# A change to a kernel

A Trainium2 kernel in raw Bass. Each change is traced through the code before it is run; then its result is given, and at the end why.

## The inputs

From the reference program:

~~~python
kernel_name = 'mk_seq_preln_d4_jaxref_r8_15c01c'
~~~

The reference program's inputs, by name, type and shape:

~~~text
L0_attn_x: float32 [8, 512, 128]
L0_attn_norm_w: float32 [128]
L0_attn_in_proj_w: float32 [512, 128]
L0_attn_out_proj_w: float32 [128, 256]
L0_attn_conv_w_f: float32 [256, 1, 4]
L0_attn_conv_b_f: float32 [256]
L0_attn_xproj_w_f: float32 [40, 256]
L0_attn_dtproj_w_f: float32 [256, 8]
L0_attn_dtproj_b_f: float32 [256]
L0_attn_A_log_f: float32 [256, 16]
L0_attn_D_f: float32 [256]
L0_attn_conv_w_b: float32 [256, 1, 4]
L0_attn_conv_b_b: float32 [256]
L0_attn_xproj_w_b: float32 [40, 256]
L0_attn_dtproj_w_b: float32 [256, 8]
L0_attn_dtproj_b_b: float32 [256]
L0_attn_A_log_b: float32 [256, 16]
L0_attn_D_b: float32 [256]
L0_ffn_gate_w: float32 [16, 128]
L0_ffn_gate_b: float32 [16]
L0_ffn_We1: float32 [16, 128, 64]
L0_ffn_be1: float32 [16, 64]
L0_ffn_We2: float32 [16, 64, 128]
L0_ffn_be2: float32 [16, 128]
L0_ffn_We3: float32 [16, 128, 64]
L0_ffn_be3: float32 [16, 64]
L0_ffn_ws1: float32 [128, 128]
L0_ffn_bs1: float32 [128]
L0_ffn_ws2: float32 [128, 128]
L0_ffn_bs2: float32 [128]
L0_ffn_ws3: float32 [128, 128]
L0_ffn_bs3: float32 [128]
L1_attn_Wq: float32 [128, 1024]
L1_attn_Wk: float32 [128, 1024]
L1_attn_Wv: float32 [128, 1024]
L1_attn_Wo: float32 [1024, 128]
L1_attn_rel_bias_table: float32 [32, 16]
L1_ffn_W: float32 [128, 128]
L1_ffn_b: float32 [128]
L1_ffn_R: float32 [8, 128]
L1_ffn_A: float32 [8, 16, 128]
L1_ffn_B: float32 [8, 128, 16]
L2_attn_W_qkv: float32 [384, 128]
L2_attn_W_o: float32 [128, 128]
L2_ffn_Wq: float32 [128, 128]
L2_ffn_bq: float32 [128]
L2_ffn_Wk: float32 [128, 128]
L2_ffn_bk: float32 [128]
L2_ffn_Wv: float32 [128, 128]
L2_ffn_bv: float32 [128]
L2_ffn_Wo: float32 [128, 128]
L2_ffn_bo: float32 [128]
L2_ffn_Wg: float32 [128, 8]
L2_ffn_bg: float32 [8]
L2_ffn_W1: float32 [8, 128, 512]
L2_ffn_b1: float32 [8, 512]
L2_ffn_W2: float32 [8, 512, 128]
L2_ffn_b2: float32 [8, 128]
L2_ffn_g1: float32 [128]
L2_ffn_be1: float32 [128]
L2_ffn_g2: float32 [128]
L2_ffn_be2: float32 [128]
L3_attn_W_qkv: float32 [384, 128]
L3_attn_W_o: float32 [128, 128]
L3_attn_W_LTM: float32 [16, 8, 8]
L3_attn_V_gs: float32 [16]
L3_attn_V_T0: float32 [16]
L3_attn_beta_tau: float32 [16]
L3_attn_beta_gm: float32 [16]
L3_attn_C_ch: float32 [16]
L3_attn_gamma: float32 [16]
L3_attn_alpha_ppd: float32 [1]
L3_attn_IC_threshold: float32 [1]
L3_ffn_Wg: float32 [8, 128]
L3_ffn_W1: float32 [8, 256, 128]
L3_ffn_b1: float32 [8, 256]
L3_ffn_A1: float32 [8, 16, 128]
L3_ffn_B1: float32 [8, 256, 16]
L3_ffn_W2: float32 [8, 128, 256]
L3_ffn_b2: float32 [8, 128]
L3_ffn_A2: float32 [8, 16, 256]
L3_ffn_B2: float32 [8, 128, 16]
L3_ffn_W3: float32 [8, 256, 128]
L3_ffn_b3: float32 [8, 256]
L3_ffn_A3: float32 [8, 16, 128]
L3_ffn_B3: float32 [8, 256, 16]
~~~

## The kernel

This version passes the check below. Parts that the changes do not touch are left out, as marked.

~~~python
from contextlib import ExitStack
import numpy as np
import concourse.bass as bass
from concourse import mybir
ALU = mybir.AluOpType
ACT = mybir.ActivationFunctionType
F32 = mybir.dt.float32
BF16 = mybir.dt.bfloat16
AX = mybir.AxisListType
P = 128
D = 128
SEQ = 512
# ... lines 13 to 16 left out
ND = DI // P
NS = 16
# ... lines 19 to 24 left out
HD = 8
# ... lines 26 to 36 left out
class Chain:
    def __init__(self, eng, sem):
        self.eng, self.sem, self.n = eng, sem, 0
    def __call__(self, ins):
        self.n += 1
        ins.then_inc(self.sem, 1)
# ... lines 43 to 45 left out
def bass_mk_seq(nc, x, cols_f, cols_b, ends, wf, wb, lora, lora_cols, onehot, table, out):
# ... lines 47 to 51 left out
    def W(name, p=P):
        o, n = cols_f[name]
        return WF[0:p, o:o + n]
    def WBF(name, p=P):
        o, n = cols_b[name]
        return WB[0:p, o:o + n]
    X = sbt(top, "X", [P, NJ, D])
    XIN = sbt(top, "XIN", [P, NJ, D])
    XN = sbt(top, "XN", [P, NJ, D])
    XT = sbt(top, "XT", [P, SEQ])
# ... lines 62 to 69 left out
    PS = [BANKS[:, i, :] for i in range(8)]
    ident = W("ident")
    ident_b = WBF("ident_b")
    c_dram = nc.dram_tensor("c_rows", [2, NS, SEQ], F32, kind="Internal").ap()
    bias_dram = nc.dram_tensor("bias_line", [H, 1024], F32, kind="Internal").ap()
    tiles = "p (j d) -> p j d"
    stale = []
    prefix = [""]
    class Stage:
        def __init__(self, name, last=False, at_end=lambda sp: None):
            self.name, self.last, self.at_end = prefix[0] + name, last, at_end
            self.ctx, self.sem_ctx, self.sems = ExitStack(), ExitStack(), []
        def __enter__(self):
            return self
        def sb(self, name, shape, dt=F32, scope=None):
            return sbt(scope or self.ctx, f"{self.name}_{name}", shape, dt)
        def sem(self, name):
            s = self.sem_ctx.enter_context(nc.semaphore(f"{self.name}_{name}"))
            self.sems.append(s)
            return s
        def __exit__(self, failed, *_):
            if failed:
                return
# ... lines 93 to 99 stand in the diff
        @block.sync
        def _(sp):
            first(sp)
# ... lines 103 to 108 stand in the diff
        stale.clear()
    def bc(ap, shape):
        return ap.to_broadcast(shape)
    def norm_tiles(st, tag, src, dst, dst_t, rms=False, gain_t=None, gain=None, shift=None, extra=None,
                   transposed=True, beside=lambda sp: None):
# ... lines 114 to 116 left out
        sq = XT if rms else None
        HALF = SEQ // 2
        with nc.Block() as block:
            clear_stale(block, beside)
            @block.gpsimd
            def _(pool):
                pool.wait_ge(shifted, 1)
                nc.gpsimd.tensor_tensor(rstd[:, :], rstd[:, :], W("minus_half")[:, 0:NJ], ALU.pow).then_inc(rooted, 1)
            @block.vector
            def _(dve):
# ... lines 127 to 142 left out
                for j in range(NJ):
                    if rms:
                        ins = nc.vector.tensor_scalar(dst[:, j, :], src[:, j, :], rstd[:, j:j + 1], None, ALU.mult)
                    else:
                        ins = nc.vector.tensor_scalar(dst[:, j, :], src[:, j, :], mv[:, j, 0:1], rstd[:, j:j + 1],
                                                      ALU.subtract, ALU.mult)
                    if gain is None:
                        ins.then_inc(normed, 1)
                if gain is not None:
                    link(ins)
                    link(nc.vector.tensor_tensor(dst[:, :, :], dst[:, :, :], bc(gain.unsqueeze(1), [P, NJ, D]), ALU.mult))
                    nc.vector.tensor_tensor(dst[:, :, :], dst[:, :, :], bc(shift.unsqueeze(1), [P, NJ, D]),
# ... lines 155 to 164 left out
            if transposed:
                @block.tensor
                def _(pe):
                    for j in range(NJ):
                        pe.wait_ge(normed, j + 1)
                        bank = PS[7] if j * P < HALF else PS[6]
                        nc.tensor.transpose(bank[:, j * P:(j + 1) * P], dst[:, j, :], ident).then_inc(turned, 1)
                @block.scalar
                def _(act):
                    act.wait_ge(turned, NJ // 2)
                    if gain_t is not None:
                        nc.scalar.activation(dst_t[:, 0:HALF], PS[7][:, 0:HALF], ACT.Copy, scale=gain_t)
                    else:
                        nc.scalar.copy(dst_t[:, 0:HALF], PS[7][:, 0:HALF])
        release_stale()
    def top2_mask(link, s, mask, E, big1, big2, rank):
# ... lines 181 to 183 left out
        other = bc(s.unsqueeze(2), [P, NJ, E, E])
        own = bc(s.unsqueeze(3), [P, NJ, E, E])
        tri = WBF(f"tri{E}").rearrange("p (g o) -> p g o", g=E)
        nc.vector.tensor_tensor(a, other, own, ALU.is_gt)
        link(nc.vector.tensor_tensor(b, other, own, ALU.is_equal))
        link(nc.vector.tensor_tensor(b, b, bc(tri.unsqueeze(1), [P, NJ, E, E]), ALU.mult))
# ... lines 190 to 192 left out
    def gates(st, src_t, w_gate, E, comb, comb_t, bias=None, grouped_bias=None, eps=None, tag="", home=None):
# ... lines 194 to 209 left out
        def exponents(act):
            act.wait_ge(shifted, 1)
            nc.scalar.activation(ex[:, :, :], lg[:, :, :], ACT.Exp).then_inc(exped, 1)
# ... lines 213 to 215 left out
        def weights(dve, beside=lambda i: None):
# ... lines 217 to 270 left out
    def head8_attention(st, parts, vals, causal, O):
# ... lines 272 to 308 left out
        with nc.Block() as block:
# ... lines 310 to 385 left out
            def _(act):
# ... lines 387 to 390 left out
                for s in range(N + LAG + 6):
# ... lines 392 to 403 left out
                    if 0 <= i < N:
# ... lines 405 to 408 left out
                        nc.scalar.activation(prob[:, i % PR, lo:hi], bank("T", i), ACT.Exp).then_inc(exped, 1)
            if causal:
                @block.gpsimd
                def _(pool):
                    for i in range(N):
                        lo = span("T", i)[0]
                        diagonal = prob[:, i % PR, lo:lo + P]
                        pool.wait_ge(exped, i + 1)
                        nc.gpsimd.affine_select(diagonal, diagonal, [[1, P]], ALU.is_ge, 0.0, base=0,
                                                channel_multiplier=-1).then_inc(kept, 1)
            @block.vector
            def _(dve):
# ... lines 421 to 423 left out
                for s in range(N + LAG + 9):
                    if s < N:
# ... lines 426 to 434 left out
                        else:
                            V.tensor_reduce(nmax[:, j, h:h + 1], bank("S", s), AX.X, ALU.max, negate=True).then_inc(maxed, 1)
                        if s % PER == PER - 1:
                            dve.wait_ge(maxed, s + 1)
                            m = nmax[:, :, GH * g:GH * (g + 1)]
                            for lvl in range(3):
                                p = part[:, :, GH * g:GH * (g + 1), SK + lvl]
                                ins = V.tensor_copy(p, m)
# ... lines 443 to 445 left out
                            ins.then_inc(split, 1)
# ... lines 447 to 459 left out
        def sb(self, name, shape, dt=F32, scope=None):
            return self.st.sb(name, shape, dt, scope=scope or self.scope)
# ... lines 462 to 466 left out
    def norm_parts(st, tag, src, dst, small, at, dst_t=None, banks=None, rms=False, sq=None, gain_t=None, gain=None,
# ... lines 468 to 476 left out
        def vector(dve):
# ... lines 478 to 498 left out
            for j in range(NJ):
                if rms:
                    ins = V.tensor_scalar(dst[:, j, :], src[:, j, :], s_rstd[:, j:j + 1], None, ALU.mult)
                else:
                    ins = V.tensor_scalar(dst[:, j, :], src[:, j, :], s_mv[:, j, 0:1], s_rstd[:, j:j + 1],
                                          ALU.subtract, ALU.mult)
                if gain is None:
                    ins.then_inc(normed, 1)
            if gain is not None:
                link(ins)
                link(V.tensor_tensor(dst[:, :, :], dst[:, :, :], bc(gain.unsqueeze(1), [P, NJ, D]), ALU.mult))
                V.tensor_tensor(dst[:, :, :], dst[:, :, :], bc(shift.unsqueeze(1), [P, NJ, D]), ALU.add).then_inc(normed, NJ)
# ... lines 511 to 517 left out
        def tensor(pe):
# ... lines 519 to 521 left out
            for j in range(NJ):
                pe.wait_ge(normed, j + 1)
                bank = banks[0] if j * P < HALF else banks[1]
                nc.tensor.transpose(bank[:, j * P:(j + 1) * P], dst[:, j, :], ident).then_inc(turned, 1)
        def scalar(act):
# ... lines 527 to 530 left out
            if gain_t is not None:
                nc.scalar.activation(dst_t[:, 0:HALF], banks[0][:, 0:HALF], ACT.Copy, scale=gain_t).then_inc(ready, 1)
            else:
                nc.scalar.copy(dst_t[:, 0:HALF], banks[0][:, 0:HALF]).then_inc(ready, 1)
        pieces = Pieces()
        pieces.gpsimd, pieces.vector, pieces.tensor, pieces.scalar = gpsimd, vector, tensor, scalar
# ... lines 537 to 545 stand in the diff
        delta = st.sb("delta", [P, 2, ND, SEQ])
        du = st.sb("du", [P, 2, ND, SEQ])
        bcs = st.sb("bcs", [96, 2, SEQ], BF16)
        ysum = du[:, 0, :, :]
        short = ExitStack()
        xi = st.sb("xi", [P, 2, ND, SEQ + PAD], scope=short)
        rem = st.sb("rem", [96, SEQ], scope=short)
        soft = st.sb("soft", [P, 2, ND, SEQ], scope=short)
        XR = soft[:, 0, 0, :].rearrange(tiles, j=NJ)
# ... lines 555 to 562 stand in the diff
                           gain_t=W("norm_w"), after=(outer.normed, NJ))
        pr, zr, conv, conved = st.sem("projected"), st.sem("padded"), st.sem("conv"), st.sem("conved")
        zed, xid, rch, silu, kept = (st.sem(n) for n in ("zed", "xid", "reversed", "silu", "residual"))
        xpd, xpb, sc, dtd, dpr = (st.sem(n) for n in ("xp_dt", "xp_bc", "bc_chain", "dt_moved", "delta_ps"))
        ab, ex, ln_, wch, dd = (st.sem(n) for n in ("abs", "exp", "ln", "soft_chain", "delta_done"))
        relued, crows, cput = (st.sem(n) for n in ("relued", "c_rows", "c_put"))
# ... lines 569 to 582 stand in the diff
                    sp.wait_ge(dd, 2)
                if m >= RC:
                    sp.wait_ge(rd, m - RC + 1)
                row = c_dram[d, n:n + 1, :]
                src = bass.AP(row.tensor, row.offset, [[0, P], [1, SEQ]])
                sp.dma_start(c_all[:, m % RC, :], src).then_inc(c_ld[m % RC], 16)
        def tensor(pe):
            yield from inner.tensor(pe)
            yield PRE
# ... lines 592 to 595 left out
            for d in range(2):
# ... lines 597 to 600 left out
                else:
                    pe.wait_ge(relued, 1)
                for t in range(ND):
                    pe.wait_ge(silu, d * ND + t + 1)
                    last = nc.tensor.matmul(PS[2][0:DTR, :], W("xp_dt")[:, (d * ND + t) * DTR:(d * ND + t + 1) * DTR],
                                            xc[:, d, t, :], start=(t == 0), stop=(t == ND - 1))
                last.then_inc(xpd, 1)
                for t in range(ND):
                    last = nc.tensor.matmul(PS[d][0:96, :], W("xp_bc")[:, (d * ND + t) * 96:(d * ND + t + 1) * 96],
                                            xc[:, d, t, :], start=(t == 0), stop=(t == ND - 1))
# ... lines 611 to 613 left out
                for t in range(ND):
                    i = d * ND + t
                    last = nc.tensor.matmul(PS[2 + t][:, :], W("dt_T", DTR + 1)[:, i * P:(i + 1) * P],
# ... lines 617 to 646 stand in the diff
                                            W("out_T")[:, t * D:(t + 1) * D], start=(t == 0), stop=(t == ND - 1))
            last.then_inc(outp, 1)
        def scalar(act):
# ... lines 650 to 652 left out
            def bc_rows(d):
                act.wait_ge(xpb, d + 1)
                nc.scalar.copy(rows_bc[:, d, :], PS[d][0:2 * NS, :]).then_inc(crows, 1)
            def off_bank(d):
                act.wait_ge(dpr, d + 1)
                nc.scalar.activation(soft[:, d, :, :], BANKS[:, 2:4, :], ACT.Abs).then_inc(ab, 1)
                nc.scalar.activation(delta[:, d, :, :], BANKS[:, 2:4, :], ACT.Relu).then_inc(relued, 1)
            yield from inner.scalar(act)
            yield PRE + 0.8
# ... lines 662 to 664 left out
            for t in range(ND):
                act.wait_ge(pr, ND + t + 1)
                nc.scalar.activation(zs[:, t, :], PS[ND + t][:, :], ACT.Silu).then_inc(zed, 1)
            for d in range(2):
                yield 24.0 + 8.0 * d
                for t in range(ND):
                    act.wait_ge(conved, d * ND + t + 1)
                    nc.scalar.activation(xc[:, d, t, :], xc[:, d, t, :], ACT.Silu).then_inc(silu, 1)
# ... lines 673 to 682 left out
            for d in range(2):
                act.wait_ge(ab, d + 1)
                nc.scalar.activation(du[:, d, :, :], soft[:, d, :, :], ACT.Exp, scale=-1.0).then_inc(ex, 1)
            for d in range(2):
# ... lines 687 to 703 stand in the diff
            yield PRE
            nc.gpsimd.memset(xi[:, :, :, 0:PAD], 0.0).then_inc(zr, 1)
            nc.gpsimd.memset(dts[:, :, :], 1.0).then_inc(zr, 1)
# ... lines 707 to 709 left out
                nc.gpsimd.tensor_copy(xi[:, 1, t, PAD:], xi[:, 0, t, SEQ + PAD - 1:PAD - 1:-1]).then_inc(rch, 1)
            for d in range(2):
                yield SCAN - 1.0 + 2.0 * d
# ... lines 713 to 723 stand in the diff
            yield from inner.vector(dve)
            V.tensor_tensor(XIN[:, :, :], XIN[:, :, :], XNM[:, :, :], ALU.add).then_inc(kept, 1)
            link = Chain(dve, conv)
            for i in range(2 * ND):
# ... lines 728 to 736 left out
                cv = xc[:, d, t, :]
                link(V.tensor_scalar(cv, xi[:, d, t, 0:SEQ], cw[:, 0:1], W("conv_b")[:, i:i + 1], ALU.mult, ALU.add))
                for k in range(1, KC):
                    if k == 2:
                        yield 17.6 + 3.2 * i
                    ins = V.scalar_tensor_tensor(cv, xi[:, d, t, k:k + SEQ], cw[:, k:k + 1], cv, ALU.mult, ALU.add)
                    if k < KC - 1:
                        link(ins)
                ins.then_inc(conved, 1)
            link = Chain(dve, sc)
            for d in range(2):
# ... lines 748 to 751 left out
                link(V.tensor_copy(bcs[:, d, :], src[0:96, :]))
                link(V.tensor_tensor(rem[:, :], src[0:96, :], bcs[:, d, :], ALU.subtract))
                V.tensor_copy(bcs[32:64, d, :], rem[32:64, :])
                link(V.tensor_copy(bcs[64:96, d, :], rem[64:96, :]))
                link(V.tensor_tensor(rem[64:96, :], rem[64:96, :], bcs[64:96, d, :], ALU.subtract))
                link(V.tensor_copy(bcs[64:96, d, :], rem[64:96, :]))
            link = Chain(dve, wch)
            for d in range(2):
# ... lines 760 to 762 left out
                link(V.tensor_scalar(low, du[:, d, :, :], 1.0, -1.0, ALU.add, ALU.add))
                link(V.tensor_tensor(low, du[:, d, :, :], low, ALU.subtract))
            for d in range(2):
                yield 46.0 + 1.5 * d
                dve.wait_ge(ln_, d + 1)
                dve.wait_ge(relued, d + 1)
# ... lines 769 to 811 stand in the diff
                dve.wait_ge(*after)
            V.tensor_tensor(X[:, :, :], XIN[:, :, :], OUT.rearrange(tiles, j=NJ), ALU.add)
        pieces = Pieces()
# ... lines 815 to 817 left out
    def experts_parts(st, tag, gate, ready, w_up, w_gate, b_up, b_gate, w_down, b_down, E, tiles_per, comb, comb_t, acc, at, step):
# ... lines 819 to 831 left out
        def tensor(pe):
# ... lines 833 to 858 left out
            for i in range(n):
                yield at + 0.2 + step * i
                last = nc.tensor.matmul(place("up", i), w_up[:, i * P:(i + 1) * P], XT[:, :], start=True, stop=True)
                if both:
                    last.then_inc(hid, 1)
                    last = nc.tensor.matmul(place("gate", i), w_gate[:, i * P:(i + 1) * P], XT[:, :], start=True, stop=True)
                last.then_inc(hid, 1)
                if i >= 1:
                    yield at + 0.2 + step * (i + 0.5)
# ... lines 868 to 870 left out
            yield at + 0.2 + step * n
# ... lines 872 to 878 left out
        def scalar(act):
            yield at + 2.5
            gate.exponents(act)
            for i in range(n):
                yield at + 0.2 + step * i + 1.0
# ... lines 884 to 930 left out
    def memory_parts(st, ready, acc, sq, at):
# ... lines 932 to 935 left out
        STEP = 3.2
# ... lines 937 to 949 left out
        reps, q_up, vd, hd, sd, gd, summed, yev, dn, added = (
            st.sem(f"mem_{n}") for n in ("reps", "q_up", "vd", "hd", "sd", "gd", "summed", "yev", "dn", "added"))
        VB, KB, QB, SUM = PS[4], PS[5], PS[6], PS[7]
# ... lines 953 to 956 left out
        def tensor(pe):
# ... lines 958 to 1004 left out
            pe.wait_ge(yev, 1)
# ... lines 1006 to 1008 left out
        def scalar(act):
# ... lines 1010 to 1030 left out
            for g in range(NG):
# ... lines 1032 to 1035 left out
                nc.scalar.activation(vrc[:, g % 2, :], VB, ACT.Copy, scale=W("coef")[:, g:g + 1]).then_inc(vd, 1)
            yield G0 + STEP * NG + 1.0
            act.wait_ge(summed, NG)
            nc.scalar.copy(yt[:, :], SUM).then_inc(yev, 1)
        def vector(dve):
# ... lines 1041 to 1072 left out
            for lvl in range(3):
                if lvl:
                    yield at + 9.5 + 1.5 * lvl
                ins = V.tensor_copy(part(1, lvl), values(1))
# ... lines 1077 to 1079 left out
            ins.then_inc(kn, 1)
# ... lines 1081 to 1100 left out
            V.tensor_tensor(acc[:, :, :], acc[:, :, :], VB.rearrange(tiles, j=NJ), ALU.add).then_inc(added, 1)
# ... lines 1102 to 1104 left out
    def last_layers(st, freed):
# ... lines 1106 to 1137 left out
        def vector(dve):
# ... lines 1139 to 1142 left out
            nc.vector.tensor_tensor(XO[:, :, :], X[:, :, :], XN[:, :, :], ALU.add).then_inc(freed, 1)
# ... lines 1144 to 1156 left out
    with Stage("init", last=True) as st:
# ... lines 1158 to 1167 left out
        with nc.Block() as block:
            @block.sync
            def _(sp):
                at = 0
                for end, sem in zip(ends, (ld_fold, ld_first, ld_rest)):
                    step = -(-(end - at) // 4)
                    for c in range(at, end, step):
                        sp.dma_start(WF[:, c:min(c + step, end)], wf[:, c:min(c + step, end)]).then_inc(sem, 16)
# ... lines 1176 to 1199 left out
            def _(pe):
                pe.wait_ge(ld_x, 48)
                for i in range(2):
                    nc.tensor.matmul(PS[6 + i][0:H, :], TB[:, :], OH[:, i * 512:(i + 1) * 512],
                                     start=True, stop=True).then_inc(line, 1)
                for i, (a, b, w) in enumerate(jobs()):
                    if i >= 4:
                        pe.wait_ge(folded, i - 3)
                    nc.tensor.matmul(PS[i % 4][:, 0:w.shape[1]], a, b, start=True, stop=True).then_inc(fold, 1)
            @block.vector
            def _(dve):
                link = Chain(dve, ch)
                V = nc.vector
                for i in range(2):
                    dve.wait_ge(line, i + 1)
                    V.tensor_copy(LN[:, i * 512:(i + 1) * 512], PS[6 + i][0:H, :]).then_inc(lined, 1)
                dve.wait_ge(ld_fold, 64)
                for i, (a, b, w) in enumerate(jobs()):
                    dve.wait_ge(fold, i + 1)
                    V.tensor_tensor(w, w, PS[i % 4][:, 0:w.shape[1]], ALU.add).then_inc(folded, 1)
                dve.wait_ge(ach, 1)
                link(V.tensor_scalar(W("A"), W("A"), -1.0, None, ALU.mult))
            @block.scalar
            def _(act):
                act.wait_ge(ld_fold, 64)
                nc.scalar.activation(W("A"), W("A"), ACT.Exp).then_inc(ach, 1)
        T = {n: st.sb(f"m_{n}", [P, NG]) for n in ("v", "a", "e", "l", "sp", "g", "t", "c", "u")}
        dv, da = st.sem("dv"), st.sem("da")
        with nc.Block() as block:
            @block.vector
            def _(dve):
                V = nc.vector
                n = [0]
                def link(ins):
                    ins.then_inc(dv, 1)
                    n[0] += 1
                    dve.wait_ge(dv, n[0])
# ... lines 1237 to 1245 left out
                link(V.tensor_tensor(t["sp"], t["l"], t["u"], ALU.add))
# ... lines 1247 to 1258 left out
            def _(act):
                t = {k: v[:, :] for k, v in T.items()}
                act.wait_ge(dv, 3)
                nc.scalar.activation(t["e"], t["a"], ACT.Exp, scale=-1.0).then_inc(da, 1)
                act.wait_ge(da, 1)
                nc.scalar.activation(t["l"], t["e"], ACT.Ln, bias=1.0).then_inc(da, 1)
                act.wait_ge(dv, 12)
                nc.scalar.activation(t["u"], t["v"], ACT.Exp, scale=-1.0).then_inc(da, 1)
                nc.scalar.activation(W("ret"), t["c"], ACT.Exp, scale=-1.0).then_inc(da, 1)
                nc.scalar.activation(t["t"], t["t"], ACT.Tanh).then_inc(da, 1)
    def run(block, *streams, first=lambda sp: None):
        @block.sync
        def _(sp):
            first(sp)
            in_turn(*(p.sync(sp) for p in streams if "sync" in p.engines))
        @block.tensor
        def _(pe):
            in_turn(*(p.tensor(pe) for p in streams))
        @block.scalar
        def _(act):
            in_turn(*(p.scalar(act) for p in streams))
        @block.gpsimd
        def _(pool):
            in_turn(*(p.gpsimd(pool) for p in streams))
        @block.vector
        def _(dve):
            in_turn(*(p.vector(dve) for p in streams))
    with Stage("first", last=True) as st:
# ... lines 1287 to 1289 left out
    def layers(b, ahead):
        def load_next(sp):
            sp.wait_ge(x_free, 16)
            sp.sem_clear(x_free)
            sp.sem_clear(xin_ld)
# ... lines 1295 to 1301 stand in the diff
            cp3, cp3_t, left = st.sb("cp3", [P, NJ, 96], BF16), st.sb("cp3_t", [96, SEQ], BF16), st.sb("left", [P, NJ, E0])
            s1, s3 = st.sb("s1", [P, 2, SEQ]), st.sb("s3", [P, 2, SEQ])
# ... lines 1304 to 1309 left out
            with nc.Block() as block:
                @block.tensor
                def _(pe):
# ... lines 1313 to 1319 left out
                    for i, r in enumerate(order):
                        if i >= 2:
                            pe.wait_ge(acted, i - 1)
                        nc.tensor.matmul(PS[i % 2], W("We1")[:, r * P:(r + 1) * P], XT[:, :], start=True, stop=True)
                        nc.tensor.matmul(PS[2 + i % 2], W("We3")[:, r * P:(r + 1) * P], XT[:, :],
# ... lines 1325 to 1333 left out
                    for r in range(NP0 + 2):
                        if r < NP0:
                            if r >= 2:
                                pe.wait_ge(weighed, r - 1)
                            nc.tensor.matmul(PS[4 + r % 2], WBF("pick_e", 96)[:, r * P:(r + 1) * P], cp3_t[:, :],
# ... lines 1339 to 1348 left out
                def _(act):
                    gate.exponents(act)
                    for i, r in enumerate(order):
                        act.wait_ge(hid, i + 1)
                        if i >= 2:
                            act.wait_ge(multiplied, i - 1)
                        nc.scalar.activation(s1[:, i % 2, :], PS[i % 2], ACT.Silu, bias=W("be1")[:, r:r + 1])
                        nc.scalar.activation(s3[:, i % 2, :], PS[2 + i % 2], ACT.Identity,
                                             bias=W("be3")[:, r:r + 1]).then_inc(acted, 1)
                    act.wait_ge(parts_turned, 1)
                    nc.scalar.copy(cp3_t[:, :], PS[7].bitcast(BF16)[0:96, 0:SEQ]).then_inc(parts_moved, 1)
                    gate.move(act)
                @block.gpsimd
                def _(pool):
                    nc.gpsimd.memset(cp3[:, :, :], 0.0).then_inc(zeroed, 1)
                    for i, r in enumerate(order):
                        pool.wait_ge(acted, i + 1)
                        nc.gpsimd.tensor_tensor(g[:, r, :], s1[:, i % 2, :], s3[:, i % 2, :], ALU.mult).then_inc(multiplied, 1)
                @block.vector
                def _(dve):
# ... lines 1369 to 1375 left out
                    for lvl in range(3):
                        part = cp3[:, :, 32 * lvl:32 * lvl + E0]
                        ins = V.tensor_copy(part, src)
                        if lvl < 2:
                            link(ins)
                            link(V.tensor_tensor(left[:, :, :], src, part, ALU.subtract))
                            src = left[:, :, :]
                    ins.then_inc(parted, 1)
                    link = Chain(dve, ch)
                    link(V.tensor_tensor(X[:, :, :], X[:, :, :], bc(W("bs2").unsqueeze(1), [P, NJ, D]), ALU.add))
# ... lines 1386 to 1389 left out
                    dve.wait_ge(down, NP0 + 2)
                    V.tensor_tensor(X[:, :, :], X[:, :, :], PS[6].rearrange(tiles, j=NJ), ALU.add)
# ... lines 1392 to 1397 stand in the diff
            EXP, TURN = 2, 4
            MAKE_AT = {0: 0, 2: 1, 4: 2}
# ... lines 1400 to 1415 left out
            weighed, emptied, projected = (st.sem(n) for n in ("weighed", "emptied", "projected"))
# ... lines 1417 to 1430 left out
            with nc.Block() as block:
                @block.sync
                def _(sp):
                    for h in range(H):
                        if h >= 4:
                            sp.wait_ge(maxed, PAIR * (h // 2 - 1))
                        line = bias_dram[h:h + 1, :]
                        src = bass.AP(line.tensor, line.offset, [[1, P], [1, TW]])
                        sp.dma_start(toep[:, h % 4, :], src).then_inc(toep_ld[h % 4], 16)
                @block.tensor
                def _(pe):
# ... lines 1442 to 1445 left out
                    def make(r, i):
                        bank = ring(place["make", r, i])
                        if i < 2:
                            last = nc.tensor.matmul(bank, W(("Wq", "Wk")[i])[:, r * P:(r + 1) * P], XT[:, :],
                                                    start=True, stop=True)
                        else:
                            for j in range(NJ):
                                last = nc.tensor.matmul(bank[:, j * P:(j + 1) * P], XT[:, j * P:(j + 1) * P],
                                                        W("Wv")[:, r * P:(r + 1) * P], start=True, stop=True)
                        last.then_inc(filled, 1)
                    def project(p):
                        pe.wait_ge(emptied, p + 1)
# ... lines 1458 to 1464 left out
                    for s in range(LAST):
# ... lines 1466 to 1487 left out
                        if kt is not None and 0 <= w < NPAIR:
                            if kt == 0:
                                pe.wait_ge(freed, place["turn", PAIR * w + PAIR - 1] + 1)
                                pe.wait_ge(freed, place["make", w, 2] + 1)
                                if w:
                                    pe.wait_ge(emptied, w)
                            for a in range(2):
                                first = PAIR * (w % 2) + a
# ... lines 1496 to 1506 left out
                    for kt in (2, 3):
                        w = NPAIR - 1
                        for a in range(2):
                            first = PAIR * (w % 2) + a
# ... lines 1511 to 1517 left out
                def _(act):
# ... lines 1519 to 1530 left out
                    def empty(w):
# ... lines 1532 to 1534 left out
                        nc.scalar.copy(ot[:, w % 2, :].rearrange("p (j t) -> p j t", j=NJ)[:, :, ::-1],
                                       PS[5].rearrange("p (j t) -> p j t", j=NJ)).then_inc(emptied, 1)
                    move(0, 0)
                    move(0, 1)
                    for s in range(LAST):
                        e = s - EXP
                        if 0 <= e < U:
# ... lines 1542 to 1544 left out
                            nc.scalar.activation(prob[:, e % NP_, :], biased[:, e % NS_, :], ACT.Exp, bias=nmax[:, e:e + 1],
                                                 scale=-1.0, accum_out=den[:, e:e + 1]).then_inc(exped, 1)
# ... lines 1547 to 1584 left out
            norm_tiles(st, "ln", X, XN, XT)
# ... lines 1586 to 1591 left out
                def _(pe):
                    gate.products(pe)
                    for j in range(NJ):
                        last = nc.tensor.matmul(PS[0][:, j * P:(j + 1) * P], XT[:, j * P:(j + 1) * P], W("A1_T"),
                                                start=True, stop=True)
                    last.then_inc(low, 1)
                    for j in range(NJ):
                        nc.tensor.matmul(PS[2][:, j * P:(j + 1) * P], XT[:, j * P:(j + 1) * P], W("W_T"),
                                         start=(j == 0), stop=False, skip_group_check=True)
                    pe.wait_ge(gated, 1)
                    for j in range(NJ):
                        last = nc.tensor.transpose(PS[1][:, j * P:(j + 1) * P], gh[:, j, :], ident)
                    last.then_inc(tn, 1)
                    pe.wait_ge(ev, 1)
                    for j in range(NJ):
                        last = nc.tensor.matmul(PS[2][:, j * P:(j + 1) * P], gh_t[:, j * P:(j + 1) * P], W("B1"),
                                                start=False, stop=(j == NJ - 1), skip_group_check=True)
                    last.then_inc(dn, 1)
                @block.vector
                def _(dve):
                    for _ in gate.weights(dve):
                        pass
                    link = Chain(dve, ch)
                    dve.wait_ge(gate.combed, 1)
                    dve.wait_ge(low, 1)
                    for j in range(NJ):
                        last = nc.vector.tensor_tensor(
                            gh[:, j, :].rearrange("p (e r) -> p e r", r=R1),
                            PS[0][:, j * P:(j + 1) * P].rearrange("p (e r) -> p e r", r=R1),
                            bc(comb[:, j, :].unsqueeze(2), [P, E1, R1]), ALU.mult)
                    last.then_inc(gated, 1)
                    link(nc.vector.tensor_tensor(X[:, :, :], X[:, :, :], bc(W("b_1").unsqueeze(1), [P, NJ, D]), ALU.add))
                    dve.wait_ge(dn, 1)
                    nc.vector.tensor_tensor(X[:, :, :], X[:, :, :], PS[2][:, :].rearrange(tiles, j=NJ), ALU.add)
                @block.scalar
                def _(act):
                    gate.exponents(act)
                    act.wait_ge(tn, 1)
                    nc.scalar.copy(gh_t[:, :], PS[1][:, :]).then_inc(ev, 1)
        def rope_attention(st, w_qkv, bias, half, causal, O):
# ... lines 1632 to 1641 left out
            with nc.Block() as block:
                @block.gpsimd
                def _(pool):
                    nc.gpsimd.memset(vals[:, :, :, HD + 1:], 0.0)
                    nc.gpsimd.memset(vals[:, :, :, HD], 1.0)
                    for j in range(NJ if bias is not None else 0):
                        pool.wait_ge(vcp, j + 1)
                        nc.gpsimd.tensor_tensor(vals[:, j, :, 0:HD], vals[:, j, :, 0:HD],
                                                bias[:, 2 * D:3 * D].rearrange("p (h v) -> p h v", v=HD), ALU.add)
                    nc.gpsimd.memset(parts[0][:, :, SK:], 0.0)
                    nc.gpsimd.memset(parts[1][:, :, SK:SM], 1.0)
                    nc.gpsimd.memset(parts[1][:, :, SM:], 0.0)
                @block.tensor
                def _(pe):
                    for j in range(NJ):
                        nc.tensor.matmul(PS[j][:, 0:3 * D], XT[:, j * P:(j + 1) * P], w_qkv,
                                         start=True, stop=True).then_inc(pj, 1)
                @block.scalar
                def _(act):
                    for j in range(NJ):
                        act.wait_ge(pj, j + 1)
                        if bias is None:
                            nc.scalar.copy(qkv[:, j, :], PS[j][:, 0:2 * D]).then_inc(qcp, 1)
                        nc.scalar.copy(vals[:, j, :, 0:HD],
                                       PS[j][:, 2 * D:3 * D].rearrange("p (h v) -> p h v", v=HD)).then_inc(vcp, 1)
                    n = 0
                    for i in range(2):
                        for where in slots[i][:2]:
                            n += 1
                            act.wait_ge(split_off, n)
                            for w in where[1:]:
                                nc.scalar.copy(part[i][:, :, :, w * HD:(w + 1) * HD], part[i][:, :, :, where[0] * HD:(where[0] + 1) * HD])
                @block.vector
                def _(dve):
# ... lines 1676 to 1705 left out
                    for i in range(2):
                        flat = rot[:, :, i * D:(i + 1) * D].rearrange("p j (h f) -> p j h f", f=HD)
                        for lvl, where in enumerate(slots[i]):
                            first = part[i][:, :, :, where[0] * HD:(where[0] + 1) * HD]
# ... lines 1710 to 1713 left out
                            V.tensor_copy(first, flat).then_inc(split_off, 1)
# ... lines 1715 to 1719 left out
        def project_back(st, tag, O, w_o, add_to, bias=None):
# ... lines 1721 to 1724 left out
                def _(pe):
                    for j in range(NJ):
                        last = nc.tensor.transpose(PS[0][:, j * P:(j + 1) * P], O[:, j, :], ident)
                    last.then_inc(tn, 1)
                    pe.wait_ge(ev, 1)
                    for j in range(NJ):
                        last = nc.tensor.matmul(PS[1][:, j * P:(j + 1) * P], ot[:, j * P:(j + 1) * P], w_o,
                                                start=True, stop=True)
                    last.then_inc(dn, 1)
                @block.scalar
                def _(act):
                    act.wait_ge(tn, 1)
                    nc.scalar.copy(ot[:, :], PS[0][:, :]).then_inc(ev, 1)
                @block.vector
                def _(dve):
                    link = Chain(dve, ch)
                    if bias is not None:
                        link(nc.vector.tensor_tensor(add_to[:, :, :], add_to[:, :, :], bc(bias.unsqueeze(1), [P, NJ, D]), ALU.add))
                    dve.wait_ge(dn, 1)
                    nc.vector.tensor_tensor(add_to[:, :, :], add_to[:, :, :], PS[1][:, :].rearrange(tiles, j=NJ), ALU.add)
        with Stage("attn2") as st:
            norm_tiles(st, "ln", X, XN, XT)
# ... lines 1747 to 1750 left out
            norm_tiles(st, "ln", X, XN, XT)
# ... lines 1752 to 1756 left out
        def clear(sp):
            for stage in stale:
                for s in stage.sems:
                    sp.sem_clear(s)
# ... lines 1761 to 1771 left out
    with nc.Block() as block:
        @block.sync
        def _(sp):
            sp.wait_ge(x_free, 16)
            sp.sem_clear(x_free)
            sp.sem_clear(ld_rest)
    top.close()
def constants():
# ... lines 1780 to 1791 left out
    b["pick"] = np.tile(np.eye(2 * NS), (3, 1))
# ... lines 1793 to 1805 left out
def kernel(**inputs):
# ... lines 1807 to 1831 left out
    first = list(consts.items())
# ... lines 1833 to 1884 left out
~~~

## The check

Each version is built for the chip and then run in the instruction-level simulator with its race detector on. The run must end, and the outputs must be finite and agree with the reference within bounds. A version can fail by a data race, a semaphore race, a deadlock, NaN or inf, wrong values, a read of memory that it has not written, or a refusal by the build. The simulator fills memory that was never written with NaN and refuses most reads of bytes that still belong to an earlier tile.

## Change 1, to the kernel above

~~~diff
--- before.py
+++ after.py
@@ -93,7 +93,7 @@
             stale.append(self)
             if self.last:
                 with nc.Block() as block:
-                    clear_stale(block, self.at_end)
+                    clear_on_all(block, self.at_end)
                 release_stale()
             self.ctx.close()
     def clear_stale(block, first=lambda sp: None):
@@ -103,6 +103,29 @@
             for stage in stale:
                 for s in stage.sems:
                     sp.sem_clear(s)
+    def clear_on_all(block, first):
+        sems = [s for stage in stale for s in stage.sems]
+        @block.sync
+        def _(sp):
+            first(sp)
+            for s in sems[0::5]:
+                sp.sem_clear(s)
+        @block.tensor
+        def _(pe):
+            for s in sems[1::5]:
+                pe.sem_clear(s)
+        @block.scalar
+        def _(act):
+            for s in sems[2::5]:
+                act.sem_clear(s)
+        @block.gpsimd
+        def _(pool):
+            for s in sems[3::5]:
+                pool.sem_clear(s)
+        @block.vector
+        def _(dve):
+            for s in sems[4::5]:
+                dve.sem_clear(s)
     def release_stale():
         for stage in stale:
             stage.sem_ctx.close()
@@ -537,9 +560,9 @@
         pieces.normed, pieces.ready = normed, ready
         return pieces
     def mamba(st, after=None):
-        STEPS = 2 * NS
-        RD, RW, RC, AHEAD = 2, 4, 2, 4
-        PRE, SCAN, STEP = 13.5, 49.0, 3.6
+        STEPS = 2 * ND * NS
+        RD, RW, RC, AHEAD, FLUSH = 3, 8, 3, 5, 4
+        PRE, SCAN, STEP = 13.5, 49.0, 1.8
         TAIL = SCAN + STEP * STEPS
         zs = st.sb("zs", [P, ND, SEQ])
         xc = st.sb("xc", [P, 2, ND, SEQ])
@@ -555,8 +578,8 @@
         dts = st.sb("dts", [DTR + 1, 2, SEQ], scope=short)
         rows_bc = st.sb("rows_bc", [2 * NS, 2, SEQ], scope=short)
         short.close()
-        work = st.sb("work", [P, RW, ND, SEQ])
-        decay = st.sb("decay", [P, RD, ND, SEQ])
+        work = st.sb("work", [P, RW, SEQ])
+        decay = st.sb("decay", [P, RD, SEQ])
         c_all = st.sb("c_all", [P, RC, SEQ])
         outer = norm_parts(st, "outer", XIN, XNM, MSMALL, 0.0, after=(xin_ld, 16))
         inner = norm_parts(st, "inner", XNM, XR, MSMALL, 8.0, dst_t=XTM, banks=(PS[1], PS[0]), rms=True, sq=XTM,
@@ -569,14 +592,16 @@
         b_cast, dec, drv, scn, rd, acc = (st.sem(n) for n in ("b_cast", "dec", "drv", "scn", "multiplied", "acc"))
         yev, dud, emptied, ych, outp = (st.sem(n) for n in ("yev", "du_done", "emptied", "ych", "outp"))
         c_ld = [st.sem(f"c_ld{i}") for i in range(RC)]
-        DRIVE, SPREAD, OUT = PS[2], PS[3], PS[2]
+        DRIVE, SPREAD, SUM, OUT = (PS[1], PS[2]), PS[3], PS[0], PS[1]
+        def step(i):
+            return i // (ND * NS), i // NS % ND, i % NS
         def sync(sp):
             for d in range(2):
                 yield 33.0 + 8.0 * d
                 sp.wait_ge(crows, d + 1)
                 sp.dma_start(c_dram[d], rows_bc[NS:2 * NS, d, :]).then_inc(cput, 16)
             for m in range(STEPS):
-                d, n = m // NS, m % NS
+                d, _, n = step(m)
                 yield SCAN + STEP * (m - 2)
                 if m == 0:
                     sp.wait_ge(cput, 32)
@@ -617,30 +642,30 @@
                                             dts[:, d, :], start=True, stop=True)
                 last.then_inc(dpr, 1)
             for s in range(STEPS + AHEAD):
-                yield SCAN + STEP * s if s < STEPS else TAIL + 1.0 + s - STEPS
                 if s < STEPS:
-                    if s % NS == 0:
-                        pe.wait_ge(sc, 5 * (s // NS + 1))
+                    d, _, n = step(s)
+                    yield SCAN + STEP * s - 0.9
+                    if s % (ND * NS) == 0:
+                        pe.wait_ge(sc, 5 * (d + 1))
                     if s == 0:
                         pe.wait_ge(relued, 2)
                         pe.wait_ge(crows, 2)
                     else:
-                        pe.wait_ge(drv, ND * s)
-                    row = WBF("pick", 96)[:, s % NS:s % NS + 1]
-                    nc.tensor.matmul(SPREAD, bc(row, [96, P]), bcs[:, s // NS, :], start=True, stop=True).then_inc(b_cast, 1)
+                        pe.wait_ge(drv, s)
+                    row = WBF("pick", 96)[:, n:n + 1]
+                    nc.tensor.matmul(SPREAD, bc(row, [96, P]), bcs[:, d, :], start=True, stop=True).then_inc(b_cast, 1)
                 m = s - AHEAD
                 if m >= 0:
                     n = m % NS
+                    yield SCAN + STEP * s + 0.2
                     pe.wait_ge(rd, m + 1)
                     if m == 0:
                         pe.wait_ge(sc, 10)
-                    if m == NS:
-                        pe.wait_ge(emptied, 1)
-                    for t in range(ND):
-                        last = nc.tensor.matmul(PS[t][:, :], ident, work[:, m % RW, t, :], start=(n == 0), stop=(n == NS - 1))
-                    last.then_inc(acc, 1)
-            yield TAIL + 8.0
-            pe.wait_ge(yev, 1)
+                    if n == 0 and m:
+                        pe.wait_ge(emptied, m // NS)
+                    nc.tensor.matmul(SUM, ident, work[:, m % RW, :], start=(n == 0), stop=(n == NS - 1)).then_inc(acc, 1)
+            yield TAIL + STEP * (AHEAD + 1) + 4.0
+            pe.wait_ge(yev, ND)
             for j in range(NJ):
                 for t in range(ND):
                     last = nc.tensor.matmul(OUT[:, j * D:(j + 1) * D], ysum[:, t, j * P:(j + 1) * P],
@@ -687,17 +712,15 @@
                 act.wait_ge(ex, d + 1)
                 nc.scalar.activation(soft[:, d, :, :], du[:, d, :, :], ACT.Ln, bias=1.0).then_inc(ln_, 1)
             for m in range(STEPS):
-                d, n = m // NS, m % NS
+                d, t, n = step(m)
                 yield SCAN + STEP * (m - 1)
                 if m == 0:
                     act.wait_ge(dd, 2)
                     act.wait_ge(cput, 32)
                 if m >= RD:
-                    act.wait_ge(scn, ND * (m - RD + 1))
-                for t in range(ND):
-                    a = (d * ND + t) * NS + n
-                    nc.scalar.activation(decay[:, m % RD, t, :], delta[:, d, t, :], ACT.Exp,
-                                         scale=W("A")[:, a:a + 1]).then_inc(dec, 1)
+                    act.wait_ge(scn, m - RD + 1)
+                a = (d * ND + t) * NS + n
+                nc.scalar.activation(decay[:, m % RD, :], delta[:, d, t, :], ACT.Exp, scale=W("A")[:, a:a + 1]).then_inc(dec, 1)
         def gpsimd(pool):
             yield from outer.gpsimd(pool)
             yield from inner.gpsimd(pool)
@@ -713,11 +736,10 @@
                 pool.wait_ge(dd, d + 1)
                 nc.gpsimd.tensor_tensor(du[:, d, :, :], delta[:, d, :, :], xc[:, d, :, :], ALU.mult).then_inc(dud, 1)
             for m in range(STEPS):
-                yield SCAN + STEP * (m + 1)
-                pool.wait_ge(scn, ND * (m + 1))
+                yield SCAN + STEP * (m + 1) + 0.6
+                pool.wait_ge(scn, m + 1)
                 pool.wait_ge(c_ld[m % RC], 16 * (m // RC + 1))
-                nc.gpsimd.tensor_tensor(work[:, m % RW, :, :], work[:, m % RW, :, :],
-                                        bc(c_all[:, m % RC, :].unsqueeze(1), [P, ND, SEQ]), ALU.mult).then_inc(rd, 1)
+                nc.gpsimd.tensor_tensor(work[:, m % RW, :], work[:, m % RW, :], c_all[:, m % RC, :], ALU.mult).then_inc(rd, 1)
         def vector(dve):
             V = nc.vector
             yield from outer.vector(dve)
@@ -769,43 +791,44 @@
                 link(V.tensor_tensor(soft[:, d, :, :], soft[:, d, :, :], xi[:, d, :, 0:SEQ], ALU.add))
                 V.tensor_tensor(delta[:, d, :, :], delta[:, d, :, :], soft[:, d, :, :], ALU.add).then_inc(dd, 1)
             link = Chain(dve, ych)
-            for s in range(STEPS):
-                d = s // NS
-                for t in range(ND):
-                    i = ND * s + t
-                    yield SCAN + STEP * (s + t / ND) + 0.6
-                    if t == 0:
-                        dve.wait_ge(b_cast, s + 1)
-                        if s % NS == 0:
-                            dve.wait_ge(dud, d + 1)
-                        if s == 0:
-                            dve.wait_ge(relued, 2)
-                        if s >= RW:
-                            dve.wait_ge(acc, s - RW + 1)
-                    if i:
-                        dve.wait_ge(scn, i)
-                    V.tensor_tensor(DRIVE, SPREAD, du[:, d, t, :], ALU.mult).then_inc(drv, 1)
-                    dve.wait_ge(drv, i + 1)
-                    dve.wait_ge(dec, i + 1)
-                    V.tensor_tensor_scan(work[:, s % RW, t, :], decay[:, s % RD, t, :], DRIVE, 0.0,
+            def flush(q):
+                d, t = q // ND, q % ND
+                dve.wait_ge(acc, NS * (q + 1))
+                if d == 0:
+                    V.scalar_tensor_tensor(ysum[:, t, :], xc[:, 0, t, :], W("D")[:, t:t + 1], SUM,
+                                           ALU.mult, ALU.add).then_inc(emptied, 1)
+                    return
+                dve.wait_ge(emptied, q)
+                V.scalar_tensor_tensor(xc[:, 1, t, :], xc[:, 1, t, :], W("D")[:, ND + t:ND + t + 1], SUM,
+                                       ALU.mult, ALU.add).then_inc(emptied, 1)
+                dve.wait_ge(emptied, q + 1)
+                link(V.tensor_tensor(ysum[:, t, :], ysum[:, t, :], xc[:, 1, t, ::-1], ALU.add))
+                V.scalar_tensor_tensor(ysum[:, t, :], ysum[:, t, :], 0.5, zs[:, t, :], ALU.mult, ALU.mult).then_inc(yev, 1)
+            for s in range(STEPS + 1):
+                yield SCAN + STEP * s + 0.4
+                if s < STEPS:
+                    d, t, n = step(s)
+                    dve.wait_ge(b_cast, s + 1)
+                    if s % (ND * NS) == 0:
+                        dve.wait_ge(dud, d + 1)
+                    if s == 0:
+                        dve.wait_ge(relued, 2)
+                    if s >= 2:
+                        dve.wait_ge(scn, s - 1)
+                    V.tensor_tensor(DRIVE[s % 2], SPREAD, du[:, d, t, :], ALU.mult).then_inc(drv, 1)
+                m = s - 1
+                if m >= 0:
+                    dve.wait_ge(drv, m + 1)
+                    dve.wait_ge(dec, m + 1)
+                    if m >= RW:
+                        dve.wait_ge(acc, m - RW + 1)
+                    V.tensor_tensor_scan(work[:, m % RW, :], decay[:, m % RD, :], DRIVE[m % 2], 0.0,
                                          ALU.mult, ALU.add).then_inc(scn, 1)
-                if s == NS + 3:
-                    yield SCAN + STEP * (s + 1)
-                    dve.wait_ge(acc, NS)
-                    for t in range(ND):
-                        ins = V.scalar_tensor_tensor(ysum[:, t, :], xc[:, 0, t, :], W("D")[:, t:t + 1], PS[t][:, :],
-                                                     ALU.mult, ALU.add)
-                    ins.then_inc(emptied, 1)
-            yield TAIL + 5.0
-            dve.wait_ge(acc, STEPS)
-            dve.wait_ge(emptied, 1)
-            for t in range(ND):
-                link(V.scalar_tensor_tensor(xc[:, 1, t, :], xc[:, 1, t, :], W("D")[:, ND + t:ND + t + 1],
-                                            PS[t][:, :], ALU.mult, ALU.add))
-                link(V.tensor_tensor(ysum[:, t, :], ysum[:, t, :], xc[:, 1, t, ::-1], ALU.add))
-                ins = V.scalar_tensor_tensor(ysum[:, t, :], ysum[:, t, :], 0.5, zs[:, t, :], ALU.mult, ALU.mult)
-            ins.then_inc(yev, 1)
-            yield TAIL + 12.0
+                if s >= NS and s % NS == FLUSH:
+                    flush(s // NS - 1)
+            yield TAIL + STEP * (AHEAD + 1) + 1.0
+            flush(2 * ND - 1)
+            yield TAIL + STEP * (AHEAD + 1) + 8.0
             dve.wait_ge(outp, 1)
             dve.wait_ge(kept, 1)
             if after is not None:
@@ -1295,7 +1318,7 @@
             if ahead:
                 sp.dma_start(XIN[:, :, :], one(xs, b + 1)).then_inc(xin_ld, 16)
         with Stage("moe0") as st:
-            norm_tiles(st, "ln", X, XN, XT, beside=load_next)
+            norm_tiles(st, "ln", X, XN, XT)
             comb, comb_t = st.sb("comb", [P, NJ, E0]), st.sb("comb_t", [E0, SEQ])
             gate = gates(st, XT, W("gate_T"), E0, comb, comb_t, grouped_bias=W("gate_b"))
             NP0 = E0 * INTER // P
@@ -1392,6 +1415,7 @@
         with Stage("attn1") as st:
             def await_weights(sp):
                 sp.wait_ge(ld_rest, 64)
+                load_next(sp)
             norm_tiles(st, "ln", X, XN, XT, beside=await_weights)
             PAIR = 2 * NJ
             U, NPAIR = H * NJ, H // 2
~~~

### Trace

1. Hunks in order.
 - `Stage.__exit__` calls `clear_on_all(block, self.at_end)` instead of `clear_stale`.
 - The new `clear_on_all` splits the stale semaphores five ways over the engines; only sync runs `first(sp)`.
 - Mamba constants: STEPS goes from 32 to 64 (one step per direction, tile and state, ND=2), with RD=3, RW=8, RC=3, AHEAD=5, FLUSH=4, STEP 1.8.
 - `work` becomes [P,8,512] and `decay` [P,3,512]. `c_all` keeps its expression with RC=3, and `c_ld` gains one semaphore.
 - Banks: DRIVE=(PS1,PS2), SPREAD=PS3, SUM=PS0, OUT=PS1.
 - The sync, tensor, scalar, gpsimd and vector loops are re-indexed. `flush(q)` replaces the two old evacuations.
 - `load_next` moves from the norm of moe0 to the norm of attn1.

2. `clear_on_all`: does a clear meet a wait? It runs in its own `nc.Block()` after the stage's blocks, and its four new streams contain only clears. Each semaphore index falls in exactly one residue of 5, so none is cleared twice. The only other instruction there is `first(sp)`, the stage's `at_end`. If an `at_end` waited on a stale semaphore, another engine's clear would race with it. The printed Stage uses with `last=True` ("init", "first") leave the default; any other such use is in lines left out. Nothing printed makes this fail.

3. Space: `work` was 4·2·512·4 = 16384 bytes and is now 8·512·4 = 16384. `decay` goes from 8192 to 6144, and `c_all` from 4096 to 6144. The total is unchanged at 28672.

4. The three buffers lie over the closed `short` region, and `c_all` now begins 2048 bytes earlier. Taken in order, xi fills about 0–8.2K, rem to 10.2K, soft to 18.2K, dts to 22.2K and rows_bc to 26.2K.
 - The first `decay` write follows `act.wait_ge(dd, 2)` and `act.wait_ge(cput, 32)`. The first covers the reads of soft and, through the delta matmul, relued and DVE, those of dts. The second covers the DMA's read of rows_bc.
 - The first `c_all` DMA waits on the same two.
 - The first scan write to `work` waits `dec` 1, which ScalarE raises only after dd 2, so the vector reads of xi, rem and soft are complete.
 The shift of `c_all` onto the tail of dts is covered by dd.

5. PSUM at the start.
 - DRIVE[1]=PS1 held the B/C projection for d=1. DVE writes PS1 at s=1, after `b_cast`≥1, which PE raises after `pe.wait_ge(crows, 2)`, so ScalarE's read is over. DVE's own reads of that bank sit earlier in its stream, in linked operations.
 - DRIVE[0]=PS2 is guarded by `dve.wait_ge(relued, 2)`, and SPREAD=PS3 by PE's wait on relued 2.
 - SUM=PS0 is first written at m=0 after sc 10 and crows 2.

6. DRIVE rotation: drive s writes DRIVE[s%2] after `scn`≥s-1, which means scans 0..s-2 are complete, including the last reader of that bank. Scan m waits `drv`≥m+1. At s=1: drive 1 goes into PS2's partner PS1 with no scn wait, then scan 0 reads PS2. At s=2 it waits scn 1, then writes PS2. SPREAD(s) waits drv s, so its old contents were consumed. No bank has two engines at once.

7. Rings.
 - `work`: scan m≥8 waits acc m-7, so matmul m-8 is done. Pool multiplies in place after scn m+1, and PE reads after rd m+1.
 - `decay`: ScalarE at m≥3 waits scn m-2, so scan m-3 is done.
 - `c_all`: the DMA for m≥3 waits rd m-2, so Pool m-3 is done. Pool had itself waited for that slot's DMA, so `c_ld[m%3]` never has two DMAs in flight. The Trainium skill's DMA page warns about exactly that sharing, and its rule of one semaphore per in-flight slot is met. At m=63: slot 0, value 16·22=352, with 22 DMAs on it.

8. Does the flush deadlock? At DVE s=20, drive 20 and scan 19 precede `flush(0)`, which waits acc 16. That is PE's m=15 at PE s=20, after SPREAD(20) (drv 20) and rd 16; Pool 15 needs scn 16, long met. PE s=21 needs drv 21, issued before the flush, then m=16 waits `emptied` 1, which the flush supplies. Likewise s=36 and 52 give emptied 2 and 3 for m=32 and 48. At s=64, 64%16=0 means no flush. The final `flush(3)` waits acc 64, from PE m=63 at s=68, the last trip of 69. The loop ends.

9. Data of the flush.
 - `ysum` is `du[:,0]`. `flush(0)` overwrites du[:,0,0], last read by drive 15; at s=20 drv 20 was awaited. `flush(1)` at s=36 overwrites du[:,0,1], last read at s=31.
 - `flush(2)` waits emptied 2, writes xc[:,1,0], waits emptied 3, adds the reversed row, links, and multiplies by zs. Pool's read of xc[:,1] ended with dud 2, awaited at s=32.
 - ScalarE wrote zs ahead of every `dec`. The PSUM page calls its queue strict FIFO, and a later `dec` was awaited.
 - yev reaches 2, matching `pe.wait_ge(yev, ND)`.

10. Values: the A column `(d*ND+t)*NS+n`, the pick column n, `bcs[:, d, :]` and the C row (d,n) all match step(i). SUM starts at n=0 and stops at n=15. The scan restarts from 0.0 each step. Operands are legal: every vector instruction has at most one PSUM tensor input, and Pool touches SBUF only.

11. OUT=PS1 was DRIVE[1]. The output matmuls wait yev 2, which follows acc 64 and so scan 63. PS1 is free.

12. Merged order with a second stream: do producers come nominally earlier? SPREAD s at 1.8s-0.9 follows drive s-1 at 1.8s-1.4. Pool m at +0.6 follows its scan at +0.4. Flush at +0.4 follows PE at +0.2. ScalarE's m=0 at 47.2 and sync's c_all load precede their producers slightly; the old constants put both even earlier. The memory stream's named banks are PS4–PS7, while mamba stays in 0–3. The other placements are left out.

13. `load_next`: XIN is still loaded after mamba's block and before the next mamba's xin_ld wait, and x_free is cleared once per pass. Whether the wait on x_free also protected the store's source XO against buffers of moe0 depends on XO's home, in omitted lines. The name `freed` shows only that X is released after XO is computed. This stays open, without a printed fault.

14. Weighing: all printed mamba counts close. The riskiest new access is DVE writing DRIVE[1] in PS1, closed by `pe.wait_ge(crows, 2)` through `b_cast`. The residue is XO's lifetime and an unseen `at_end`, either of which would be a race. A pass is expected.

Verdict before the run: it passes the check (chance of passing: 77 in 100).

### Result

The version passed the check.

## Why change 1 passed

A near version deadlocked:

~~~text
DeadlockException: Deadlock detected!
simulate(): machine quiescent with 52 timeline(s) still parked — deadlock:
  core 0 I-1022: parked on SemWait { wait: SyncWait { sync_type: semaphore, id: 153, ant_name: Some("first_scn"), wait_mode: sem_ge_imm, wait_value: Some(20), wait_reg: None }, receive_overhead_ns: 8 }
  core 0 I-1398: parked on SemWait { wait: SyncWait { sync_type: semaphore, id: 150, ant_name: Some("first_b_cast"), wait_mode: sem_ge_imm, wait_value: Some(21), wait_reg: None }, receive_overhead_ns: 11 }
[cut]
~~~

From that version to this one:

~~~diff
--- before.py
+++ after.py
@@ -562,5 +562,5 @@
     def mamba(st, after=None):
         STEPS = 2 * ND * NS
-        RD, RW, RC, AHEAD, FLUSH = 3, 8, 3, 3, 5
+        RD, RW, RC, AHEAD, FLUSH = 3, 8, 3, 5, 4
         PRE, SCAN, STEP = 13.5, 49.0, 1.8
         TAIL = SCAN + STEP * STEPS
~~~

The tightest place is the circular dependence between the tensor and vector queues. At m=16 the tensor engine stops at `pe.wait_ge(emptied, m // NS)`, having already issued SPREAD(16+AHEAD). `flush(0)`, which raises `emptied`, stands in the vector queue after drive 16+FLUSH, and that drive waits `b_cast` for 17+FLUSH. The code therefore needs AHEAD ≥ FLUSH.

`RD, RW, RC, AHEAD, FLUSH = 3, 8, 3, 5, 4` meets this. The tensor engine blocks at s=21 with `b_cast` able to reach 22, while drive 20 needs 21. The flush's other need, `dve.wait_ge(acc, NS * (q + 1))`, is served at s=20, whose SPREAD needs only drive 19. Flushes 1 and 2 repeat the pattern 16 and 32 steps later, and `flush(3)` follows the loop.

The near version had AHEAD 3 and FLUSH 5. Its tensor engine blocked at s=19, so `b_cast` stopped at 20. The vector engine at s=20 waited for 21, which is the message's `first_b_cast` 21. Scan 19 comes after that drive, so `scn` stopped at 19. The parked `first_scn` 20 is likely Pool's m=19 or ScalarE's m=22; the message does not name the engine. `flush(0)` at s=21 was never reached.

The trace in hindsight. The forecast was right. Step 8 decided it: it walked s=20 on the vector queue and s=20 and 21 on the tensor queue, and showed that drive 20 and `acc` 16 are reachable before the wait on `emptied` 1. It did not state the margin AHEAD ≥ FLUSH, and step 14 named DRIVE[1] as the riskiest access instead. Steps 5, 6, 11 and 14 swap the two drive banks: `(PS[1], PS[2])` makes DRIVE[0] PS1 and DRIVE[1] PS2, so DVE writes PS1 at s=0 and PS2 at s=1. Their conclusions hold all the same, because drive 0 already waits for `b_cast` 1, which follows `pe.wait_ge(crows, 2)`, and for `relued` 2, and OUT is written only after every scan. Steps 2, 12 and 13 leave points open on left-out lines: an unseen `at_end`, other bank placements, and the home of XO. Step 4 assumes that buffers are placed one after another. The pass shows that the checker found no fault in any of these; it proves nothing about a chip.

To carry over. When an in-order queue runs AHEAD steps before an accumulation that waits for an evacuation, and the evacuation stands FLUSH steps later in its consumer's queue, check that everything issued before the evacuation is fed by what was issued before the wait; here that is AHEAD ≥ FLUSH.
